# A change to a kernel

A Trainium2 kernel in raw Bass. Each change is traced through the code before it is run; then its result is given, and at the end why.

## The inputs

The reference program's inputs, by name, type and shape:

~~~text
L0_attn_x: float32 [2, 1024, 128]
L0_attn_W_qkv: float32 [384, 128]
L0_attn_b_qkv: float32 [384]
L0_ffn_gate_w: float32 [8, 128]
L0_ffn_experts_gate_up: float32 [8, 352, 128]
L0_ffn_experts_down: float32 [8, 128, 176]
L0_ffn_shared_gate_w: float32 [352, 128]
L0_ffn_shared_up_w: float32 [352, 128]
L0_ffn_shared_down_w: float32 [128, 352]
L0_ffn_shared_expert_gate_w: float32 [1, 128]
L1_attn_wq: float32 [128, 128]
L1_attn_wk: float32 [128, 128]
L1_attn_wv: float32 [128, 128]
L1_attn_wo: float32 [128, 128]
L1_ffn_ln_g: float32 [128]
L1_ffn_ln_b: float32 [128]
L1_ffn_wq: float32 [128, 128]
L1_ffn_wk: float32 [128, 128]
L1_ffn_wv: float32 [128, 128]
L1_ffn_wo: float32 [128, 128]
L1_ffn_gate_w: float32 [8, 128]
L1_ffn_w1: float32 [8, 128, 512]
L1_ffn_b1: float32 [8, 512]
L1_ffn_w2: float32 [8, 512, 128]
L1_ffn_b2: float32 [8, 128]
L2_attn_Wq: float32 [128, 128]
L2_attn_Wk: float32 [128, 128]
L2_attn_Wv: float32 [128, 128]
L2_attn_Wo: float32 [128, 128]
L2_ffn_W_fc: float32 [512, 128]
L2_ffn_ln_w: float32 [512]
L2_ffn_ln_b: float32 [512]
L2_ffn_W_proj: float32 [128, 512]
L3_attn_q_w: float32 [128, 128]
L3_attn_q_b: float32 [128]
L3_attn_k_w: float32 [128, 128]
L3_attn_k_b: float32 [128]
L3_attn_v_w: float32 [128, 128]
L3_attn_v_b: float32 [128]
L3_attn_o_w: float32 [128, 128]
L3_attn_o_b: float32 [128]
L3_attn_ln1_w: float32 [128]
L3_attn_ln1_b: float32 [128]
L3_attn_ln2_w: float32 [128]
L3_attn_ln2_b: float32 [128]
L3_attn_dec_w: float32 [128, 16]
L3_attn_dec_b: float32 [16]
L3_attn_f1_w: float32 [128, 512]
L3_attn_f1_b: float32 [512]
L3_attn_f2_w: float32 [512, 128]
L3_attn_f2_b: float32 [128]
L3_ffn_w1: float32 [512, 128]
L3_ffn_b1: float32 [512]
L3_ffn_w2: float32 [128, 512]
L3_ffn_b2: float32 [128]
~~~

## The kernel

This version passes the check below. Parts that the changes do not touch are left out, as marked.

~~~python
import struct
from collections import namedtuple
from contextlib import ExitStack
import concourse.bass as bass
from concourse import mybir
F32 = mybir.dt.float32
BF16 = mybir.dt.bfloat16
ACT = mybir.ActivationFunctionType
ALU = mybir.AluOpType
AXX = mybir.AxisListType.X
P = 128
D = 128
BATCH, SEQ = 2, 1024
TOKENS = BATCH * SEQ
TILES = TOKENS // P
CHUNK = 512
CHUNKS = TOKENS // CHUNK
TPC = CHUNK // P
# ... lines 19 to 23 left out
PAIRS = WAYS // 2
TAIL = INTER - P
FF = 512
FT = FF // P
TP = 0
# ... lines 29 to 35 left out
    def settle(self, eng, ins):
        self.done(ins)
        eng.wait_ge(self.sem, self.base + self.n)
# ... lines 39 to 41 left out
def macaron(nc, a, out):
    with ExitStack() as ctx:
# ... lines 44 to 47 left out
        def sems(tag, names):
            return Sems(nc, tag, names)
        ps = ctx.enter_context(nc.psum_tensor("ps", [P, 8, 512], F32))[:, :, :]
        x = sb("x", [P, TILES * D])
        xnT = sb("xnT", [P, TOKENS])
        res = sb("res", [P, TILES * D])
        xn = sb("xn", [P, 2, TPC, D])
# ... lines 55 to 58 left out
        shift = sb("shift", [P, CHUNKS, TPC])
        rstd = sb("rstd", [P, CHUNKS, TPC])
        rstd1 = sb("rstd1", [P, CHUNKS, TPC])
# ... lines 62 to 66 left out
        ones = sb("ones", [P, P])
# ... lines 68 to 94 left out
        class Carve:
            def __init__(self):
                self.at = 0
            def __call__(self, n, dt=F32):
                words = n if dt == F32 else n // 2
                view = arena[:, self.at:self.at + words]
                self.at += words
                assert self.at <= ARENA, self.at
                return view if dt == F32 else view.bitcast(dt)
# ... lines 104 to 112 left out
        def col(name, k=0):
            return cols[:, col_at[name] + k:col_at[name] + k + 1]
# ... lines 115 to 118 left out
        def norm_stats(dve, s, t, src, g):
            b = g % CHUNKS
            for n in range(TPC):
                last = nc.vector.bn_stats(stat[:, b, n, :], src(n))
            t.settle(dve, last)
            for n in range(TPC):
                last = nc.vector.bn_aggr(mv[:, b, n, :], stat[:, b, n, :])
            last.then_inc(s.stats, 1)
        def norm_apply(dve, s, src, dst, g):
            b = g % CHUNKS
            dve.wait_ge(s.rstd, g + 1)
            for n in range(TPC):
                last = nc.vector.tensor_scalar(dst(n), src(n), mv[:, b, n, 0:1],
                                               rstd[:, b, n:n + 1], ALU.subtract, ALU.mult)
            return last
        def norm_chunk(dve, s, t, rows_of, ch, g0=0, k0=0):
# ... lines 135 to 153 left out
        def x_rows(ch):
            return lambda n: x[:, ch * CHUNK + n * D:ch * CHUNK + (n + 1) * D]
        def res_rows(ch):
            return lambda n: res[:, ch * CHUNK + n * D:ch * CHUNK + (n + 1) * D]
# ... lines 158 to 160 left out
        def ahead_apply(dve, s, g, after, turned=CHUNKS):
# ... lines 162 to 165 left out
        def norm_gpsimd(pool, s, t, g, double=False):
            if g == 0:
                pool.sem_inc(s.rstd, 1)
                return
            rstd_gpsimd(pool, s, t, g, double)
# ... lines 171 to 184 left out
        def norm_tensor(pe, s, k, bank=TP):
            pe.wait_ge(s.xn, k + 1)
            if k:
                pe.wait_ge(s.xT, k)
            for n in range(TPC):
                last = nc.tensor.transpose(ps[:, bank, n * P:(n + 1) * P], xn[:, k % 2, n, :],
                                           ident[:, :])
            last.then_inc(s.tp, 1)
# ... lines 193 to 195 left out
        RING, FIRST_UP, Y_BANK, GATE = 5, 1, 6, 7
        LAG, HID_RING = 10, 13
        GROUPS = ((0, 1), (1, CHUNKS))
        def moe(tag, after):
# ... lines 200 to 202 left out
            sg = c(3 * CHUNK).rearrange("p (n t) -> p n t", n=3)
# ... lines 204 to 207 left out
            ex = c(TILES * 9).rearrange("p (n e) -> p n e", e=9)
# ... lines 209 to 214 left out
            wd = dram(f"{tag}_w", [CHUNKS, 9, CHUNK])
# ... lines 216 to 237 left out
            def tensor(pe):
                def up(n):
# ... lines 240 to 251 left out
                def down(n):
                    ch, i = divmod(n, ALL_HID)
                    if n == 0:
                        pe.wait_ge(s.shift, 2)
                    if i == 0 and ch:
                        pe.wait_ge(s.ycopy, ch)
                    pe.wait_ge(s.hw, n + 1)
                    nc.tensor.matmul(ps[:, Y_BANK, :], moe_dn[:, i * D:(i + 1) * D],
                                     hid[:, n % HID_RING, :], start=i == 0, stop=i == ALL_HID - 1)\
                        .then_inc(s.dn, 1)
# ... lines 262 to 276 left out
                def turn_logits(g):
                    first, end = GROUPS[g]
                    pe.wait_ge(s.gcopy, end)
                    bank = GATE if g == 0 else Y_BANK
# ... lines 281 to 319 left out
            def scalar(act):
                def copy_turned(ch):
                    act.wait_ge(s.tp, ch + 1)
                    nc.scalar.activation(xnT[:, ch * CHUNK:(ch + 1) * CHUNK], ps[:, TP, :], ACT.Copy)\
                        .then_inc(s.xT, 1)
# ... lines 325 to 375 left out
            def vector(dve):
                t = Tally(s.vec)
                def gating(g):
# ... lines 379 to 381 left out
                    bank = GATE if g == 0 else Y_BANK
# ... lines 383 to 398 left out
                    low = lower.rearrange("p (e f) -> p e f", e=8).unsqueeze(1).to_broadcast([P, m, 8, 8])
# ... lines 400 to 430 left out
                def add(ch):
# ... lines 432 to 460 left out
        def attention(tag, after, hd, full, rope, scale, double):
# ... lines 462 to 695 left out
            def tensor(pe):
                def project(ch, side):
# ... lines 698 to 700 left out
                    banks = proj_banks(ch, side)
# ... lines 702 to 765 left out
                def out_project(ch, n):
# ... lines 767 to 863 left out
                if double:
                    pe.wait_ge(s.x, CHUNKS)
                    xf = xnT.rearrange("p (m t) -> p m t", m=2)
                    def up(e):
                        for f in range(FT):
                            if e:
                                pe.wait_ge(s.gel, 4 * (e - 1) + f + 1)
                            nc.tensor.matmul(ps[:, 2 + f, 0:2 * P], w1[:, e * FF + f * P:e * FF + (f + 1) * P],
                                             xf[:, :, e * P:(e + 1) * P], start=True, stop=True)\
                                .then_inc(s.up, 1)
                    def dn(e):
# ... lines 875 to 892 left out
            def scalar(act):
                act.sem_inc(s.ex, 3)
                act.sem_inc(s.ocp, 1)
                def copy_turned(ch):
                    act.wait_ge(s.tp, ch + 1)
                    t = slice(ch * CHUNK, (ch + 1) * CHUNK)
                    if double:
                        nc.scalar.activation(xnT[:, t], ps[:, TURNED, :], ACT.Identity,
                                             bias=col("ln_b"), scale=col("ln_g")).then_inc(s.xT, 1)
                    else:
                        nc.scalar.activation(xnT[:, t], ps[:, TURNED, :], ACT.Copy).then_inc(s.xT, 1)
# ... lines 904 to 984 left out
                if double:
                    for e in range(EXPERTS):
                        for f in range(FT):
# ... lines 988 to 990 left out
                            nc.scalar.activation(hT2[:, e % 2, f, :], ps[:, 2 + f, 0:2 * P], ACT.Gelu,
                                                 bias=col("b1_l1", FT * e + f)).then_inc(s.gel, 1)
# ... lines 993 to 1064 left out
            def vector(dve):
# ... lines 1066 to 1078 left out
                def rotate(ch, side):
                    tt = slice((ch % 2) * CHUNK, (ch % 2 + 1) * CHUNK)
                    m = ch % 2
                    b0, b1 = proj_banks(ch, side)
# ... lines 1083 to 1168 left out
            return dict(early=table, sync=sync, tensor=tensor, scalar=scalar, gpsimd=gpsimd, vector=vector,
                        sems=s)
        hid2 = sb("hid2", [P, 2 * FT * 2 * P])
        def retention(tag, after):
# ... lines 1173 to 1186 left out
            HEADS = 4 * GROUP
# ... lines 1188 to 1196 left out
            def sync(sp):
                for dst, name in ((tab, "r0_tab"), (blocks, "same"), (one_of, "one_of"),
                                  (place, "place")):
                    sp.dma_start(dst, a[name]).then_inc(s.tab, 16)
# ... lines 1201 to 1292 left out
            def scalar(act):
                def copy_turned(ch):
                    act.wait_ge(s.tp, ch + 1)
                    nc.scalar.activation(xnT[:, ch * CHUNK:(ch + 1) * CHUNK], ps[:, TP, :], ACT.Copy)\
                        .then_inc(s.xT, 1)
# ... lines 1298 to 1309 left out
                def single_heads(w):
# ... lines 1311 to 1314 left out
                    for j in range(GROUP):
                        h = GROUP * g + j
                        last = nc.scalar.activation(qz[:, w % 3, j, :],
                                                    qT[:, ch * CHUNK:(ch + 1) * CHUNK], ACT.Identity,
                                                    bias=one_of[:, HEADS:HEADS + 1],
# ... lines 1320 to 1337 left out
            def vector(dve):
                t = Tally(s.vec)
                norm_chunk(dve, s, t, x_rows, 0)
                for ch in range(CHUNKS):
                    if ch + 1 < CHUNKS:
                        norm_chunk(dve, s, t, x_rows, ch + 1)
                    tt = slice((ch % 2) * CHUNK, (ch % 2 + 1) * CHUNK)
# ... lines 1345 to 1377 left out
                def add(ch):
# ... lines 1379 to 1399 left out
        def ternary_mlp(tag, after):
# ... lines 1401 to 1403 left out
            hT = c(2 * FF).rearrange("p (n f) -> p n f", n=2)
# ... lines 1405 to 1409 left out
            def tensor(pe):
                def up(n):
                    if n >= 2:
                        pe.wait_ge(s.gel, n - 1)
                    nc.tensor.matmul(ps[:, 1 + n % 2, :], xnT[:, n * P:(n + 1) * P], w2fc[:, :],
                                     start=True, stop=True).then_inc(s.up, 1)
                def turn(n):
                    pe.wait_ge(s.hn, n + 1)
                    if n >= 2:
                        pe.wait_ge(s.hT, n - 1)
# ... lines 1420 to 1423 left out
                def down(n):
                    pe.wait_ge(s.hT, n + 1)
                    if n >= 2 * TPC:
                        pe.wait_ge(s.x, n // TPC - 1)
                    for f in range(FT):
                        last = nc.tensor.matmul(ps[:, 5 + n // TPC % 2, n % TPC * P:(n % TPC + 1) * P],
                                                hT[:, n % 2, f * P:(f + 1) * P], w2pj[:, f, :],
                                                start=f == 0, stop=f == FT - 1)
                    last.then_inc(s.y, 1)
                norm_tensor(pe, s, 0)
                norm_tensor(pe, s, 1)
                for n in range(TILES + 3):
                    if n % TPC == 0 and n // TPC + 2 < CHUNKS:
                        norm_tensor(pe, s, n // TPC + 2)
                    if n < TILES:
                        pe.wait_ge(s.xT, n // TPC + 1)
# ... lines 1440 to 1444 left out
            def scalar(act):
                def copy_turned(ch):
                    act.wait_ge(s.tp, ch + 1)
                    nc.scalar.activation(xnT[:, ch * CHUNK:(ch + 1) * CHUNK], ps[:, TP, :], ACT.Copy)\
                        .then_inc(s.xT, 1)
                copy_turned(0)
                copy_turned(1)
                for n in range(TILES + 2):
                    if n % TPC == 0 and n // TPC + 2 < CHUNKS:
                        copy_turned(n // TPC + 2)
                    if n < TILES:
                        act.wait_ge(s.up, n + 1)
                        if n >= 2:
                            act.wait_ge(s.hn, n - 1)
                        nc.scalar.activation(hh[:, n % 2, :], ps[:, 1 + n % 2, :], ACT.Gelu)\
                            .then_inc(s.gel, 1)
                    if n >= 2:
# ... lines 1462 to 1470 left out
                        last.then_inc(s.hT, 1)
# ... lines 1472 to 1484 left out
            def vector(dve):
# ... lines 1486 to 1488 left out
                for n in range(TILES + 1):
                    if n % TPC == 0 and n // TPC + 2 < CHUNKS:
                        norm_chunk(dve, s, t, x_rows, n // TPC + 2)
                    if n < TILES:
                        k = n % 2
                        dve.wait_ge(s.gel, n + 1)
# ... lines 1495 to 1509 left out
            def add(dve, ch):
                dve.wait_ge(s.y, TPC * (ch + 1))
                r = slice(ch * CHUNK, (ch + 1) * CHUNK)
                nc.vector.scalar_tensor_tensor(x[:, r], ps[:, 5 + ch % 2, :], 0.5, x[:, r],
                                               ALU.mult, ALU.add).then_inc(s.x, 1)
            return dict(tensor=tensor, scalar=scalar, gpsimd=gpsimd, vector=vector, sems=s)
        def mlp_tensor(pe, s, w_in, w_out, b_row, hT):
            def up(ch):
                for f in range(FT):
                    if ch:
                        pe.wait_ge(s.gel, 4 * (ch - 1) + f + 1)
                    nc.tensor.matmul(ps[:, 1 + f, :], w_in[:, f * P:(f + 1) * P],
                                     xnT[:, ch * CHUNK:(ch + 1) * CHUNK], start=True, stop=True)\
                        .then_inc(s.up, 1)
            def down(ch):
                pe.wait_ge(s.gel, 4 * ch + 4)
                if ch >= 2:
                    pe.wait_ge(s.x, ch - 1)
                for n in range(TPC):
                    at = ps[:, 5 + ch % 2, n * P:(n + 1) * P]
                    for f in range(FT):
                        nc.tensor.matmul(at, hT[:, ch % 2, f, n * P:(n + 1) * P], w_out[:, f, :],
                                         start=f == 0, stop=False)
                    last = nc.tensor.matmul(at, ones[0:1, :], row(b_row), start=False, stop=True)
                last.then_inc(s.y, 1)
            norm_tensor(pe, s, 0)
            for ch in range(CHUNKS + 1):
                if ch + 1 < CHUNKS:
                    norm_tensor(pe, s, ch + 1)
                if ch < CHUNKS:
                    pe.wait_ge(s.xT, ch + 1)
                    up(ch)
                if ch:
                    down(ch - 1)
        def mlp_gelu(act, s, hT, bias_name, ch):
            for f in range(FT):
                act.wait_ge(s.up, 4 * ch + f + 1)
                if ch >= 2:
# ... lines 1548 to 1554 stand in the diff
            def tensor(pe):
                mlp_tensor(pe, s, w3a, w3b, ROW_L3B2, hT)
            def scalar(act):
                for ch in range(CHUNKS + 1):
                    if ch < CHUNKS:
                        act.wait_ge(s.tp, ch + 1)
                        nc.scalar.activation(xnT[:, ch * CHUNK:(ch + 1) * CHUNK], ps[:, TP, :],
                                             ACT.Copy).then_inc(s.xT, 1)
                    if ch:
                        mlp_gelu(act, s, hT, "l3w_b1", ch - 1)
# ... lines 1565 to 1570 left out
            def vector(dve):
                t = Tally(s.vec)
                norm_chunk(dve, s, t, x_rows, 0)
                norm_chunk(dve, s, t, x_rows, 1)
                for ch in range(CHUNKS):
                    if ch + 2 < CHUNKS:
                        norm_chunk(dve, s, t, x_rows, ch + 2)
                    dve.wait_ge(s.y, ch + 1)
                    r = slice(ch * CHUNK, (ch + 1) * CHUNK)
                    nc.vector.scalar_tensor_tensor(x[:, r], ps[:, 5 + ch % 2, :], 0.5,
                                                   x[:, r], ALU.mult, ALU.add).then_inc(s.x, 1)
                    if ch == 2:
# ... lines 1583 to 1641 stand in the diff
                        pe.wait_ge(s.oT, 1)
                    for h in range(2):
# ... lines 1644 to 1720 stand in the diff
                        last = nc.scalar.activation(res_rows(ch)(n), x_rows(ch)(n), ACT.Identity,
# ... lines 1722 to 1738 stand in the diff
                    outer_gpsimd(pool, s, t, ch)
                    pool.wait_ge(s.rstd1, ch + 1)
                    t.settle(pool, nc.gpsimd.tensor_tensor(shift[:, ch, :], mv[:, ch, :, 0], rstd1[:, ch, :],
# ... lines 1742 to 1781 stand in the diff
                    if item:
                        v = 8 * b + item - 1
                        src = ps[:, 2 * (v % 2):2 * (v % 2) + 2, :].rearrange("p b t -> p (b t)")
                        dve.wait_ge(s.vps, v + 1)
                        nc.vector.scalar_tensor_tensor(src, src, col("l3_vb", item - 1), phk[:, bb],
                                                       ALU.add, ALU.mult).then_inc(s.kv, 1)
                        dve.wait_ge(s.kv, v + 1)
                    else:
                        src = phk[:, bb]
                    if n >= 3:
                        dve.wait_ge(s.acc, n - 2)
                    nc.vector.tensor_tensor_scan(fw[:, n % 3, :], lam[:, bb], src, 0.0,
                                                 ALU.mult, ALU.add).then_inc(s.fw, 1)
                    nc.vector.tensor_tensor_scan(
                        bw[:, n % 3, 0:SEQ - 1][:, ::-1], src[:, 1:SEQ][:, ::-1],
                        lam[:, b * SEQ + 1:(b + 1) * SEQ][:, ::-1], 0.0, ALU.add, ALU.mult)\
                        .then_inc(s.bw, 1)
                def denominators(b):
                    bb = slice(b * SEQ, (b + 1) * SEQ)
                    dve.wait_ge(s.acc, 9 * b + 1)
                    nc.vector.tensor_scalar(oT[:, bb], ps[:, 6:8, :].rearrange("p b t -> p (b t)"),
# ... lines 1803 to 1846 stand in the diff
        gam = cw(8)
        def boot_sync(sp):
            for dst, name in ((x, "x"), (ident, "ident"), (masks, "masks"), (lower, "lower"),
                              (cols[:, 0:n_cols - 4], "cols"), (rows[0:1, :], "rows"), (raw_fc, "fc2"),
                              (raw_pj, "pj2"), (raw_a, "w13"), (raw_b, "w23")):
                sp.dma_start(dst, a[name]).then_inc(boot.const, 16)
            for dst, name in ((moe_gate, "gate0"), (moe_up, "up0"), (moe_dn, "down0")):
                sp.dma_start(dst, a[name]).then_inc(moe_sem, 16)
        NBOOT = 160
        def boot_gpsimd(pool):
            pool.wait_ge(boot.bw, 1)
# ... lines 1858 to 1875 left out
        def boot_vector(dve):
            t = Tally(boot.vec)
            dve.wait_ge(boot.const, NBOOT)
            nc.vector.memset(neghalf[:, :], -0.5).then_inc(boot.bw, 1)
# ... lines 1880 to 1915 left out
            ahead_apply(dve, boot, 0, "single", 0)
        ROOT8 = 1.0 / 8.0 ** 0.5
        layers = [
            (moe, ("m0",)),
            (retention, ("a0",)),
            (moe, ("m1",)),
            (attention, ("f1", 4, True, None, 0.5, True)),
            (attention, ("a1", 8, False, "r1", ROOT8, False)),
            (attention, ("f2", 4, True, None, 0.5, True)),
# ... lines 1925 to 1931 stand in the diff
        last_sems = sems("final", "out")
        def finish_sync(sp):
            sp.dma_start(out.rearrange("(n p) d -> p n d", p=P),
                         x.rearrange("p (n d) -> p n d", d=D)).then_inc(last_sems.out, 16)
            sp.wait_ge(last_sems.out, 16)
        def run(part, ahead=None):
            loaded = [nc.alloc_semaphore(name=f"{ahead}_loaded")] if ahead in WEIGHTS else []
            def sync(sp):
                if "early" in part:
                    part["early"](sp)
                if loaded:
                    total = load_projections(sp, loaded[0], ahead)
                if "sync" in part:
                    part["sync"](sp)
                if loaded:
                    sp.wait_ge(loaded[0], total)
# ... lines 1948 to 1958 left out
            nc.clear_and_free_semaphores(list(part["sems"]) + loaded)
            nc.all_engine_barrier()
        run(dict(sync=boot_sync, tensor=boot_tensor, scalar=boot_scalar, vector=boot_vector,
                 gpsimd=boot_gpsimd, sems=boot))
        for n, (make, args) in enumerate(layers):
            after = None
            if n + 1 < len(layers):
                double = layers[n + 1][0] is lion or layers[n + 1][1][-1] is True
                after = "outer" if double else "single"
            run(make(args[0], after, *args[1:]), layers[n + 1][1][0] if after else None)
        run(dict(sync=finish_sync, sems=last_sems))
def _layout(i):
# ... lines 1971 to 1984 left out
    dn = np.asarray(i["L0_ffn_experts_down"])
    sg, su, sd = (np.asarray(i["L0_ffn_shared_" + n + "_w"]) for n in ("gate", "up", "down"))
# ... lines 1987 to 1989 left out
    up = np.zeros((UPS_, P, D), f)
    down = np.zeros((P, PAIRS * 3, D), f)
# ... lines 1992 to 2036 left out
    for k, by in (("1", by8), ("2", by8), ("f", by4)):
        o["wq" + k], o["wk" + k] = c(o["wq" + k][:, by]), c(o["wk" + k][:, by])
    o["w1_1"] = c(np.asarray(i["L1_ffn_w1"]).transpose(1, 0, 2)).reshape(D, EXPERTS * FF)
    o["w2_1"] = c(np.asarray(i["L1_ffn_w2"]).reshape(EXPERTS, FT, P, D).transpose(2, 0, 1, 3))\
        .reshape(P, EXPERTS * FT * D)
    o["fc2"] = T(i["L2_ffn_W_fc"])
    o["pj2"] = c(np.asarray(i["L2_ffn_W_proj"]).T.reshape(FT, P, D).transpose(1, 0, 2)).reshape(P, FF)
    o["w13"] = T(i["L3_ffn_w1"])
    o["w23"] = c(np.asarray(i["L3_ffn_w2"]).T.reshape(FT, P, D).transpose(1, 0, 2)).reshape(P, FF)
    o["wd3"] = c(np.asarray(i["L3_attn_dec_w"])[:, feat // hd])
# ... lines 2047 to 2053 stand in the diff
    o["sel"] = c(np.stack([same * (e_of == k)[None, :].astype(f) for k in range(8)], 1))
    b = {"b_q": bqkv[:D], "b_qs": bqkv[:D][half_perm], "b_k": bqkv[D:2 * D],
         "b_ks": bqkv[D:2 * D][half_perm], "ln_g": i["L1_ffn_ln_g"], "ln_b": i["L1_ffn_ln_b"]}
    parts = [np.asarray(b[n]).reshape(P, 1) for n in ("b_q", "b_qs", "b_k", "b_ks", "ln_g", "ln_b")]
    parts.append(np.asarray(i["L1_ffn_b1"]).reshape(EXPERTS * FT, P).T)
    for n in ("L3_ffn_b1", "L2_ffn_ln_w", "L2_ffn_ln_b", "L3_attn_f1_b"):
        parts.append(np.asarray(i[n]).reshape(FT, P).T)
    parts += [np.asarray(i[f"L3_attn_{n}_b"]).reshape(P, 1) for n in "qk"]
    parts.append(np.repeat(np.asarray(i["L3_attn_dec_b"]), 8).reshape(P, 1))
    parts.append(np.repeat(np.asarray(i["L3_attn_v_b"]).reshape(16, 8), 8, 0))
# ... lines 2064 to 2068 left out
UPS_ = 6 * PAIRS
# ... lines 2070 to 2084 left out
~~~

## The check

Each version is built for the chip and then run in the instruction-level simulator with its race detector on. The run must end, and the outputs must be finite and agree with the reference within bounds. A version can fail by a data race, a semaphore race, a deadlock, NaN or inf, wrong values, a read of memory that it has not written, or a refusal by the build. The simulator fills memory that was never written with NaN and refuses most reads of bytes that still belong to an earlier tile.

## Change 1, to the kernel above

~~~diff
--- before.py
+++ after.py
@@ -1548,7 +1548,7 @@
                     act.wait_ge(s.y, ch - 1)
                 nc.scalar.activation(hT[:, ch % 2, f, :], ps[:, 1 + f, :], ACT.Gelu,
                                      bias=col(bias_name, f)).then_inc(s.gel, 1)
-        def binary_mlp(tag, after):
+        def binary_mlp(tag, after, loads=None):
             c = Carve()
             hT = c(2 * FT * CHUNK).rearrange("p (n f t) -> p n f t", n=2, f=FT)
             s = sems(tag, "stats rstd xn tp xT vec pool up gel y x")
@@ -1583,59 +1583,81 @@
                         dve.wait_ge(s.x, 1)
                         ahead_stats(dve, s, t, CHUNKS, after)
                         ahead_apply(dve, s, CHUNKS, after)
-            return dict(tensor=tensor, scalar=scalar, gpsimd=gpsimd, vector=vector, sems=s)
+            part = dict(tensor=tensor, scalar=scalar, gpsimd=gpsimd, vector=vector, sems=s)
+            if loads:
+                part["sync"] = loads
+            return part
+        scan_weights = Carve()
+        scan_weights.at = 2 * FT * CHUNK
+        scan_sem = nc.alloc_semaphore(name="scan_weights")
+        wq3, wk3, wo3, wd3 = (scan_weights(D) for _ in range(4))
+        wv3 = scan_weights(8 * D).rearrange("p (e m) -> p e m", e=8)
+        f13 = scan_weights(FF)
+        f23 = scan_weights(FF).rearrange("p (f d) -> p f d", f=FT)
+        sel3 = scan_weights(8 * P).rearrange("p (e m) -> p e m", e=8)
+        same3 = scan_weights(P)
+        bias3 = scan_weights(2 * D).rearrange("p (k d) -> p k d", k=2)
+        SCAN_LOADS = ((wq3, "wq3"), (wk3, "wk3"), (wd3, "wd3"), (wv3, "wv3"), (same3, "same"), (sel3, "sel"),
+                      (wo3, "wo3"), (bias3, "bias3"), (f13, "f13"), (f23, "f23"))
+        def load_scan_weights(sp):
+            for dst, name in SCAN_LOADS:
+                sp.dma_start(dst, a[name]).then_inc(scan_sem, 16)
         def lion(tag, after):
             c = Carve()
-            wq, wk, wo, wd = (c(D) for _ in range(4))
-            wv = c(8 * D).rearrange("p (e m) -> p e m", e=8)
-            f1 = c(FF)
-            f2 = c(FF).rearrange("p (f d) -> p f d", f=FT)
-            sel = c(8 * P).rearrange("p (e m) -> p e m", e=8)
-            same = c(P)
+            hT = c(2 * FT * CHUNK).rearrange("p (n f t) -> p n f t", n=2, f=FT)
+            c.at = scan_weights.at
             phq = c(TOKENS)
             phk = c(TOKENS)
             lam = c(TOKENS)
-            low = c(2 * CHUNK).rearrange("p (n t) -> p n t", n=2)
+            low = c(2 * CHUNKS * CHUNK).rearrange("p (n k t) -> p n k t", n=CHUNKS, k=2)
             fw = c(3 * SEQ).rearrange("p (n t) -> p n t", n=3)
             bw = c(3 * SEQ).rearrange("p (n t) -> p n t", n=3)
             oT = c(TOKENS)
-            rowo = c(2 * D)
-            hT = c(2 * FT * CHUNK).rearrange("p (n f t) -> p n f t", n=2, f=FT)
-            s = sems(tag, "w stats rstd rstd1 shift resid xn tp xT vec pool pj mn ex vps kv fw bw fq bq acc dn oT y r up gel x")
-            def sync(sp):
-                for dst, name in ((wq, "wq3"), (wk, "wk3"), (wv, "wv3"), (wo, "wo3"), (wd, "wd3"),
-                                  (f1, "f13"), (f2, "f23"), (sel, "sel"), (same, "same")):
-                    sp.dma_start(dst, a[name]).then_inc(s.w, 16)
-                sp.dma_start(rowo[0:1, :], a["rows3"]).then_inc(s.w, 16)
-            NW = 160
+            s = sems(tag, "stats rstd rstd1 shift resid xn tp xT vec pool pj mn rl ex sg vps kv fw bw fq bq blast acc dn oT "
+                          "y rb r xr up gel x")
+            Q_BANK, K_BANK, D_BANK = (1, 4, 1, 4), (2, 5, 2, 5), (3, 6, 7, 3)
+            OUT_BANK, UP_BANK, DOWN_BANK = (6, 7, 4, 5), (1, 6, 7, 2), (3, 4)
             def tensor(pe):
-                pe.wait_ge(s.w, NW)
-                norm_tensor(pe, s, 0)
-                for ch in range(CHUNKS):
+                def project(ch):
                     pe.wait_ge(s.xT, ch + 1)
                     t = slice(ch * CHUNK, (ch + 1) * CHUNK)
-                    for k, w in enumerate((wq, wk, wd)):
-                        if ch:
-                            pe.wait_ge(s.ex, 3 * (ch - 1) + k + 1)
-                        nc.tensor.matmul(ps[:, 1 + k, :], w, xnT[:, t], start=True, stop=True)\
+                    for k, (w, bank) in enumerate(((wq3, Q_BANK[ch]), (wk3, K_BANK[ch]))):
+                        if ch >= 2:
+                            pe.wait_ge(s.ex, 2 * (ch - 2) + k + 1)
+                        nc.tensor.matmul(ps[:, bank, :], w, xnT[:, t], start=True, stop=True)\
                             .then_inc(s.pj, 1)
-                    if ch + 1 < CHUNKS:
-                        norm_tensor(pe, s, ch + 1)
+                    if ch == 3:
+                        pe.wait_ge(s.sg, 1)
+                    nc.tensor.matmul(ps[:, D_BANK[ch], :], wd3, xnT[:, t], start=True, stop=True)\
+                        .then_inc(s.pj, 1)
                 def value(n):
                     b, e = divmod(n, 8)
+                    if n == 0:
+                        pe.wait_ge(s.xT, CHUNKS)
+                        pe.wait_ge(s.ex, 5)
+                        pe.wait_ge(s.rl, 1)
+                    if n == 1:
+                        pe.wait_ge(s.ex, 6)
+                        pe.wait_ge(s.rl, 2)
+                        pe.wait_ge(s.sg, CHUNKS)
                     if n >= 2:
                         pe.wait_ge(s.bw, (n - 2) // 8 * 9 + (n - 2) % 8 + 2)
                     for h in range(2):
                         last = nc.tensor.matmul(ps[:, 2 * (n % 2) + h, :],
-                                                wv[:, e, :],
+                                                wv3[:, e, :],
                                                 xnT[:, b * SEQ + h * CHUNK:b * SEQ + (h + 1) * CHUNK],
                                                 start=True, stop=True)
                     last.then_inc(s.vps, 1)
                 def gather(n):
                     b, item = divmod(n, 9)
                     e = item - 1 if item else 8
-                    w = sel[:, e, :] if e < 8 else same
+                    w = sel3[:, e, :] if e < 8 else same3
                     pe.wait_ge(s.fq, n + 1)
+                    if n == 0:
+                        pe.wait_ge(s.sg, 3)
+                    if n == 1:
+                        pe.wait_ge(s.ex, 8)
+                        pe.wait_ge(s.rl, 4)
                     if b and e == 8:
                         pe.wait_ge(s.dn, 1)
                     if b and e == 0:
@@ -1644,77 +1666,128 @@
                         nc.tensor.matmul(ps[:, (4 if e < 8 else 6) + h, :], w,
                                          fw[:, n % 3, h * CHUNK:(h + 1) * CHUNK],
                                          start=e in (0, 8), stop=False, skip_group_check=True)
-                    pe.wait_ge(s.bq, n + 1)
+                    if n < 17:
+                        pe.wait_ge(s.bq, n + 1)
+                    else:
+                        pe.wait_ge(s.blast, 1)
                     for h in range(2):
                         last = nc.tensor.matmul(ps[:, (4 if e < 8 else 6) + h, :], w,
                                                 bw[:, n % 3, h * CHUNK:(h + 1) * CHUNK],
                                                 start=False, stop=e in (7, 8), skip_group_check=True)
                     last.then_inc(s.acc, 1)
-                pe.wait_ge(s.ex, 3 * CHUNKS)
+                def out_project(ch):
+                    pe.wait_ge(s.oT, (1, 1, 2, 3)[ch])
+                    if ch < 2:
+                        pe.wait_ge(s.dn, 2)
+                    for n in range(TPC):
+                        t = slice(ch * CHUNK + n * P, ch * CHUNK + (n + 1) * P)
+                        last = nc.tensor.matmul(ps[:, OUT_BANK[ch], n * P:(n + 1) * P], oT[:, t], wo3,
+                                                start=True, stop=True)
+                    last.then_inc(s.y, 1)
+                def up(ch, f):
+                    if ch:
+                        pe.wait_ge(s.gel, 4 * (ch - 1) + f + 1)
+                    elif f in (1, 2):
+                        pe.wait_ge(s.r, f)
+                    elif f == 3:
+                        pe.wait_ge(s.bw, 18)
+                    if f == 0:
+                        pe.wait_ge(s.xT, CHUNKS + ch + 1)
+                    nc.tensor.matmul(ps[:, UP_BANK[f], :], f13[:, f * P:(f + 1) * P],
+                                     xnT[:, ch * CHUNK:(ch + 1) * CHUNK], start=True, stop=True)\
+                        .then_inc(s.up, 1)
+                def down(k):
+                    pe.wait_ge(s.gel, 4 * k + 4)
+                    if k == 1:
+                        pe.wait_ge(s.r, 3)
+                    if k >= 2:
+                        pe.wait_ge(s.x, k - 1)
+                    for n in range(TPC):
+                        at = ps[:, DOWN_BANK[k % 2], n * P:(n + 1) * P]
+                        for f in range(FT):
+                            last = nc.tensor.matmul(at, hT[:, k % 2, f, n * P:(n + 1) * P], f23[:, f, :],
+                                                    start=f == 0, stop=f == FT - 1)
+                    last.then_inc(s.y, 1)
+                norm_tensor(pe, s, 0)
+                pe.wait_ge(scan_sem, 16 * len(SCAN_LOADS))
+                for ch in range(CHUNKS):
+                    project(ch)
+                    if ch + 1 < CHUNKS:
+                        norm_tensor(pe, s, ch + 1)
                 value(0)
                 value(1)
                 nv = 2
-                for n in range(18):
+                for n in range(17):
                     if n % 9 and nv < 16:
                         value(nv)
                         nv += 1
                     gather(n)
-                for ch in range(CHUNKS):
-                    if ch % 2 == 0:
-                        pe.wait_ge(s.oT, ch // 2 + 1)
-                    if ch >= 2:
-                        pe.wait_ge(s.r, ch - 1)
-                    for n in range(TPC):
-                        t = slice(ch * CHUNK + n * P, ch * CHUNK + (n + 1) * P)
-                        at = ps[:, 2 + ch % 2, n * P:(n + 1) * P]
-                        nc.tensor.matmul(at, oT[:, t], wo, start=True, stop=False)
-                        last = nc.tensor.matmul(at, ones[0:1, :], rowo[0:1, 0:D], start=False, stop=True)
-                    last.then_inc(s.y, 1)
+                    if n == 12:
+                        out_project(0)
+                        out_project(1)
+                pe.wait_ge(s.bw, 17)
                 norm_tensor(pe, s, CHUNKS)
-                for ch in range(CHUNKS + 1):
-                    if ch + 1 < CHUNKS:
-                        norm_tensor(pe, s, CHUNKS + ch + 1)
-                    if ch < CHUNKS:
-                        pe.wait_ge(s.xT, CHUNKS + ch + 1)
-                        for f in range(FT):
-                            if ch:
-                                pe.wait_ge(s.gel, 4 * (ch - 1) + f + 1)
-                            nc.tensor.matmul(ps[:, 1 + f, :], f1[:, f * P:(f + 1) * P],
-                                             xnT[:, ch * CHUNK:(ch + 1) * CHUNK], start=True, stop=True)\
-                                .then_inc(s.up, 1)
-                    if ch:
-                        k = ch - 1
-                        pe.wait_ge(s.gel, 4 * k + 4)
-                        if k >= 2:
-                            pe.wait_ge(s.x, k - 1)
-                        for n in range(TPC):
-                            at = ps[:, 5 + k % 2, n * P:(n + 1) * P]
-                            for f in range(FT):
-                                nc.tensor.matmul(at, hT[:, k % 2, f, n * P:(n + 1) * P], f2[:, f, :],
-                                                 start=f == 0, stop=False)
-                            last = nc.tensor.matmul(at, ones[0:1, :], rowo[0:1, D:2 * D], start=False,
-                                                    stop=True)
-                        last.then_inc(s.y, 1)
+                for f in range(3):
+                    up(0, f)
+                norm_tensor(pe, s, CHUNKS + 1)
+                gather(17)
+                up(0, 3)
+                for f in range(3):
+                    up(1, f)
+                out_project(2)
+                out_project(3)
+                up(1, 3)
+                down(0)
+                norm_tensor(pe, s, CHUNKS + 2)
+                down(1)
+                norm_tensor(pe, s, CHUNKS + 3)
+                for ch in range(2, CHUNKS):
+                    for f in range(FT):
+                        up(ch, f)
+                for ch in range(2, CHUNKS):
+                    down(ch)
             def scalar(act):
                 def copy_turned(k, gain, offset):
                     act.wait_ge(s.tp, k + 1)
                     t = slice(k % CHUNKS * CHUNK, (k % CHUNKS + 1) * CHUNK)
                     nc.scalar.activation(xnT[:, t], ps[:, TP, :], ACT.Identity, bias=col(offset),
                                          scale=col(gain)).then_inc(s.xT, 1)
-                copy_turned(0, "l3_g1", "l3_o1")
-                for ch in range(CHUNKS):
+                def exponent(ch, k):
                     t = slice(ch * CHUNK, (ch + 1) * CHUNK)
-                    for k, dst in enumerate((phq, phk, lam)):
-                        if k < 2:
-                            act.wait_ge(s.mn, 2 * ch + k + 1)
-                            nc.scalar.activation(dst[:, t], ps[:, 1 + k, :], ACT.Exp,
-                                                 bias=col(("l3_qb", "l3_kb")[k])).then_inc(s.ex, 1)
-                        else:
-                            act.wait_ge(s.pj, 3 * ch + 3)
-                            nc.scalar.activation(dst[:, t], ps[:, 3, :], ACT.Sigmoid,
-                                                 bias=col("l3_db")).then_inc(s.ex, 1)
-                    if ch + 1 < CHUNKS:
-                        copy_turned(ch + 1, "l3_g1", "l3_o1")
+                    if ch < 2:
+                        act.wait_ge(s.mn, 2 * ch + k + 1)
+                    else:
+                        act.wait_ge(s.pj, 3 * ch + k + 1)
+                    nc.scalar.activation((phq, phk)[k][:, t], ps[:, (Q_BANK, K_BANK)[k][ch], :], ACT.Exp,
+                                         bias=col(("l3_qb", "l3_kb")[k])).then_inc(s.ex, 1)
+                def positive(ch, k):
+                    nc.scalar.activation(low[:, ch, k, :], ps[:, (Q_BANK, K_BANK)[k][ch], :], ACT.Relu,
+                                         bias=col(("l3_qb", "l3_kb")[k])).then_inc(s.rl, 1)
+                def decay(ch):
+                    act.wait_ge(s.pj, 3 * ch + 3)
+                    nc.scalar.activation(lam[:, ch * CHUNK:(ch + 1) * CHUNK], ps[:, D_BANK[ch], :],
+                                         ACT.Sigmoid, bias=col("l3_db")).then_inc(s.sg, 1)
+                def gelu(ch, f):
+                    act.wait_ge(s.up, 4 * ch + f + 1)
+                    if ch >= 2:
+                        act.wait_ge(s.y, CHUNKS + ch - 1)
+                    nc.scalar.activation(hT[:, ch % 2, f, :], ps[:, UP_BANK[f], :], ACT.Gelu,
+                                         bias=col("l3_f1b", f)).then_inc(s.gel, 1)
+                for ch in range(2):
+                    copy_turned(ch, "l3_g1", "l3_o1")
+                    exponent(ch, 0)
+                    exponent(ch, 1)
+                copy_turned(2, "l3_g1", "l3_o1")
+                decay(0)
+                decay(1)
+                for ch in range(2, CHUNKS):
+                    for k in range(2):
+                        exponent(ch, k)
+                        positive(ch, k)
+                    if ch == 2:
+                        copy_turned(3, "l3_g1", "l3_o1")
+                decay(2)
+                decay(3)
                 for ch in range(CHUNKS):
                     act.wait_ge(s.shift, ch + 1)
                     for n in range(TPC):
@@ -1722,17 +1795,27 @@
                                                     bias=shift[:, ch, n:n + 1], scale=rstd1[:, ch, n:n + 1])
                     last.then_inc(s.resid, 1)
                 copy_turned(CHUNKS, "l3_g2", "l3_o2")
-                for ch in range(CHUNKS):
-                    if ch + 1 < CHUNKS:
-                        copy_turned(CHUNKS + ch + 1, "l3_g2", "l3_o2")
+                for f in range(3):
+                    gelu(0, f)
+                copy_turned(CHUNKS + 1, "l3_g2", "l3_o2")
+                gelu(0, 3)
+                for f in range(FT):
+                    gelu(1, f)
+                copy_turned(CHUNKS + 2, "l3_g2", "l3_o2")
+                copy_turned(CHUNKS + 3, "l3_g2", "l3_o2")
+                for ch in range(2, CHUNKS):
                     for f in range(FT):
-                        act.wait_ge(s.up, 4 * ch + f + 1)
-                        if ch >= 2:
-                            act.wait_ge(s.y, CHUNKS + ch - 1)
-                        nc.scalar.activation(hT[:, ch % 2, f, :], ps[:, 1 + f, :], ACT.Gelu,
-                                             bias=col("l3_f1b", f)).then_inc(s.gel, 1)
+                        gelu(ch, f)
             def gpsimd(pool):
                 t = Tally(s.pool)
+                def add_bias(to, k, ch):
+                    at = to[:, ch * CHUNK:(ch + 1) * CHUNK].rearrange("p (n d) -> p n d", n=TPC)
+                    return nc.gpsimd.tensor_tensor(at, at, bias3[:, k, :].unsqueeze(1).to_broadcast([P, TPC, D]),
+                                                   ALU.add)
+                def add_residual(ch):
+                    r = slice(ch * CHUNK, (ch + 1) * CHUNK)
+                    pool.wait_ge(s.r, ch + 1)
+                    nc.gpsimd.tensor_tensor(x[:, r], x[:, r], res[:, r], ALU.add).then_inc(s.xr, 1)
                 for ch in range(CHUNKS):
                     norm_gpsimd(pool, s, t, ch, True)
                 for ch in range(CHUNKS):
@@ -1742,40 +1825,66 @@
                                                            ALU.mult))
                     nc.gpsimd.tensor_scalar(shift[:, ch, :], shift[:, ch, :], -1.0, None, ALU.mult)\
                         .then_inc(s.shift, 1)
+                pool.wait_ge(scan_sem, 16 * len(SCAN_LOADS))
                 for n in range(18):
                     bb = slice(n // 9 * SEQ, (n // 9 + 1) * SEQ)
                     pool.wait_ge(s.fw, n + 1)
                     nc.gpsimd.tensor_tensor(fw[:, n % 3, :], fw[:, n % 3, :], phq[:, bb], ALU.mult)\
                         .then_inc(s.fq, 1)
-                    pool.wait_ge(s.bw, n + 1)
-                    nc.gpsimd.tensor_tensor(bw[:, n % 3, :], bw[:, n % 3, :], phq[:, bb], ALU.mult)\
-                        .then_inc(s.bq, 1)
-                for ch in range(CHUNKS):
-                    norm_gpsimd(pool, s, t, CHUNKS + ch)
+                    if n < 17:
+                        pool.wait_ge(s.bw, n + 1)
+                        nc.gpsimd.tensor_tensor(bw[:, n % 3, :], bw[:, n % 3, :], phq[:, bb], ALU.mult)\
+                            .then_inc(s.bq, 1)
+                    if 2 <= n < 2 + CHUNKS:
+                        pool.wait_ge(s.resid, n - 1)
+                        add_bias(res, 0, n - 2).then_inc(s.rb, 1)
+                    if 2 + CHUNKS <= n < 2 + 2 * CHUNKS:
+                        last = add_bias(x, 1, n - 2 - CHUNKS)
+                        if n == 1 + 2 * CHUNKS:
+                            t.settle(pool, last)
+                    if n == 13:
+                        norm_gpsimd(pool, s, t, CHUNKS)
+                        norm_gpsimd(pool, s, t, CHUNKS + 1)
+                    if n in (15, 16):
+                        add_residual(n - 15)
+                norm_gpsimd(pool, s, t, CHUNKS + 2)
+                norm_gpsimd(pool, s, t, CHUNKS + 3)
+                add_residual(2)
+                add_residual(3)
                 if after:
                     rstd_gpsimd(pool, s, t, 2 * CHUNKS, after == "outer")
             def vector(dve):
                 t = Tally(s.vec)
+                def positive(ch, k):
+                    dve.wait_ge(s.pj, 3 * ch + k + 1)
+                    nc.vector.tensor_scalar(low[:, ch, k, :], ps[:, (Q_BANK, K_BANK)[k][ch], :],
+                                            col(("l3_qb", "l3_kb")[k]), 0.0, ALU.add, ALU.max)\
+                        .then_inc(s.mn, 1)
+                def feature(ch, k):
+                    tt = slice(ch * CHUNK, (ch + 1) * CHUNK)
+                    dst = (phq, phk)[k]
+                    dve.wait_ge(s.ex, 2 * ch + k + 1)
+                    if ch >= 2:
+                        dve.wait_ge(s.rl, 2 * (ch - 2) + k + 1)
+                    return nc.vector.scalar_tensor_tensor(dst[:, tt], dst[:, tt], 1.0, low[:, ch, k, :],
+                                                          ALU.min, ALU.add)
+                def decay(ch):
+                    tt = slice(ch * CHUNK, (ch + 1) * CHUNK)
+                    dve.wait_ge(s.sg, ch + 1)
+                    return nc.vector.tensor_scalar(lam[:, tt], lam[:, tt], 1e-8, None, ALU.max)
                 norm_chunk(dve, s, t, x_rows, 0)
                 norm_chunk(dve, s, t, x_rows, 1)
-                for ch in range(CHUNKS):
-                    tt = slice(ch * CHUNK, (ch + 1) * CHUNK)
-                    for k, b in enumerate(("l3_qb", "l3_kb")):
-                        dve.wait_ge(s.pj, 3 * ch + k + 1)
-                        nc.vector.tensor_scalar(low[:, k, :], ps[:, 1 + k, :], col(b), 0.0, ALU.add,
-                                                ALU.max).then_inc(s.mn, 1)
-                    for k, dst in enumerate((phq, phk)):
-                        dve.wait_ge(s.ex, 3 * ch + k + 1)
-                        last = nc.vector.scalar_tensor_tensor(dst[:, tt], dst[:, tt], 1.0,
-                                                              low[:, k, :], ALU.min, ALU.add)
-                    if ch + 2 < CHUNKS:
-                        norm_chunk(dve, s, t, x_rows, ch + 2)
-                    dve.wait_ge(s.ex, 3 * ch + 3)
-                    t.settle(dve, nc.vector.tensor_scalar(lam[:, tt], lam[:, tt], 1e-8, None,
-                                                          ALU.max))
+                for ch in range(2):
+                    positive(ch, 0)
+                    positive(ch, 1)
+                    feature(ch, 0)
+                    feature(ch, 1)
+                    norm_chunk(dve, s, t, x_rows, ch + 2)
                 nc.vector.memset(bw[:, 0, SEQ - 1:SEQ], 0.0)
                 nc.vector.memset(bw[:, 1, SEQ - 1:SEQ], 0.0)
-                t.settle(dve, nc.vector.memset(bw[:, 2, SEQ - 1:SEQ], 0.0))
+                nc.vector.memset(bw[:, 2, SEQ - 1:SEQ], 0.0)
+                decay(0)
+                t.settle(dve, decay(1))
                 def scans(n):
                     b, item = divmod(n, 9)
                     bb = slice(b * SEQ, (b + 1) * SEQ)
@@ -1803,44 +1912,64 @@
                                             1e-6, None, ALU.max).then_inc(s.dn, 1)
                     dve.wait_ge(s.dn, b + 1)
                     t.settle(dve, nc.vector.reciprocal(oT[:, bb], oT[:, bb]))
-                def quotients(b):
-                    bb = slice(b * SEQ, (b + 1) * SEQ)
-                    dve.wait_ge(s.acc, 9 * b + 9)
-                    nc.vector.tensor_tensor(oT[:, bb], oT[:, bb],
-                                            ps[:, 4:6, :].rearrange("p b t -> p (b t)"),
+                def quotients(tt, banks, n):
+                    dve.wait_ge(s.acc, n)
+                    nc.vector.tensor_tensor(oT[:, tt], oT[:, tt], ps[:, banks, :].rearrange("p b t -> p (b t)"),
                                             ALU.mult).then_inc(s.oT, 1)
+                def add_out(ch):
+                    r = slice(ch * CHUNK, (ch + 1) * CHUNK)
+                    dve.wait_ge(s.y, ch + 1)
+                    dve.wait_ge(s.rb, ch + 1)
+                    nc.vector.tensor_tensor(res[:, r], res[:, r], ps[:, OUT_BANK[ch], :], ALU.add)\
+                        .then_inc(s.r, 1)
+                    dve.wait_ge(s.r, ch + 1)
+                    norm_stats(dve, s, t, res_rows(ch), CHUNKS + ch)
+                def second_norm(ch):
+                    k = CHUNKS + ch
+                    dve.wait_ge(s.tp, k - 1)
+                    norm_apply(dve, s, res_rows(ch), lambda n: xn[:, k % 2, n, :], k).then_inc(s.xn, 1)
                 for n in range(18):
                     scans(n)
+                    if n == 0:
+                        feature(2, 0)
+                        feature(2, 1)
+                    if n == 1:
+                        feature(3, 0)
+                        feature(3, 1)
+                    if n == 3:
+                        decay(2)
+                        t.settle(dve, decay(3))
                     if n == 9:
-                        quotients(0)
+                        quotients(slice(0, SEQ), slice(4, 6), 9)
                     if n % 9 == 2:
                         denominators(n // 9)
-                quotients(1)
+                    if n == 13:
+                        add_out(0)
+                        add_out(1)
+                    if n == 14:
+                        second_norm(0)
+                        second_norm(1)
+                dve.wait_ge(s.bw, 18)
+                nc.vector.tensor_tensor(bw[:, 17 % 3, :], bw[:, 17 % 3, :], phq[:, SEQ:2 * SEQ], ALU.mult)\
+                    .then_inc(s.blast, 1)
+                quotients(slice(2 * CHUNK, 3 * CHUNK), slice(4, 5), 18)
+                quotients(slice(3 * CHUNK, 4 * CHUNK), slice(5, 6), 18)
+                add_out(2)
+                add_out(3)
+                second_norm(2)
+                second_norm(3)
                 for ch in range(CHUNKS):
+                    dve.wait_ge(s.y, CHUNKS + ch + 1)
+                    dve.wait_ge(s.xr, ch + 1)
                     r = slice(ch * CHUNK, (ch + 1) * CHUNK)
-                    dve.wait_ge(s.y, ch + 1)
-                    dve.wait_ge(s.resid, ch + 1)
-                    nc.vector.tensor_tensor(res[:, r], res[:, r], ps[:, 2 + ch % 2, :], ALU.add)\
-                        .then_inc(s.r, 1)
-                dve.wait_ge(s.r, CHUNKS)
-                for ch in range(CHUNKS):
-                    r = slice(ch * CHUNK, (ch + 1) * CHUNK)
-                    last = nc.vector.tensor_tensor(x[:, r], x[:, r], res[:, r], ALU.add)
-                t.settle(dve, last)
-                norm_chunk(dve, s, t, res_rows, 0, CHUNKS, CHUNKS)
-                norm_chunk(dve, s, t, res_rows, 1, CHUNKS, CHUNKS)
-                for ch in range(CHUNKS):
-                    if ch + 2 < CHUNKS:
-                        norm_chunk(dve, s, t, res_rows, ch + 2, CHUNKS, CHUNKS)
-                    dve.wait_ge(s.y, CHUNKS + ch + 1)
-                    r = slice(ch * CHUNK, (ch + 1) * CHUNK)
-                    nc.vector.tensor_tensor(x[:, r], x[:, r], ps[:, 5 + ch % 2, :], ALU.add)\
+                    nc.vector.tensor_tensor(x[:, r], x[:, r], ps[:, DOWN_BANK[ch % 2], :], ALU.add)\
                         .then_inc(s.x, 1)
-                    if ch == 2:
+                    if ch == 1:
                         dve.wait_ge(s.x, 1)
                         ahead_stats(dve, s, t, 2 * CHUNKS, after)
+                    if ch == 2:
                         ahead_apply(dve, s, 2 * CHUNKS, after, 2 * CHUNKS)
-            return dict(sync=sync, tensor=tensor, scalar=scalar, gpsimd=gpsimd, vector=vector, sems=s)
+            return dict(tensor=tensor, scalar=scalar, gpsimd=gpsimd, vector=vector, sems=s)
         cw = Carve()
         raw_fc, raw_pj, raw_a, raw_b = (cw(FF) for _ in range(4))
         tmp_v, tmp_s = cw(FF), cw(FF)
@@ -1925,7 +2054,7 @@
             (ternary_mlp, ("t1",)),
             (attention, ("a2", 8, False, "r2", ROOT8, False)),
             (ternary_mlp, ("t2",)),
-            (binary_mlp, ("b1",)),
+            (binary_mlp, ("b1", load_scan_weights)),
             (lion, ("l3",)),
             (binary_mlp, ("b2",)),
         ]
@@ -2047,7 +2176,7 @@
     o["wv3"] = c(np.stack([o["wv3"][:, feat // hd * hd + k] for k in range(hd)], 1))
     o["f13"] = c(np.asarray(i["L3_attn_f1_w"]))
     o["f23"] = c(np.asarray(i["L3_attn_f2_w"]).reshape(FT, P, D).transpose(1, 0, 2))
-    o["rows3"] = np.concatenate([np.asarray(i["L3_attn_o_b"]), np.asarray(i["L3_attn_f2_b"])])[None]
+    o["bias3"] = np.tile(np.stack([np.asarray(i["L3_attn_o_b"]), np.asarray(i["L3_attn_f2_b"])])[None], (P, 1, 1))
     h_of, e_of = feat // hd, feat % hd
     same = (h_of[:, None] == h_of[None, :]).astype(f)
     o["same"] = same
~~~

### Trace

1. Hunks in order.
- `binary_mlp` gains `loads`, stored as `part["sync"]`. Ten weight views move to a `Carve` starting at word 4096, guarded by the long-lived `scan_sem`.
- `lion` gets a new arena layout, `low` per chunk, new bank tables, and semaphores `rl sg blast rb xr`.
- PE is rescheduled: `project`, `out_project`, `up`, `down`, and `gather(17)` held back.
- ACT has new `exponent/positive/decay/gelu`.
- Pool adds the biases and the residual.
- DVE has new `feature/decay/add_out/second_norm`, split `quotients`, and does the last bw product itself.
- The `layers` entry for b1 gains an argument. Host `rows3` becomes `bias3`.

2. Does the call plumbing hold? `make(args[0], after, *args[1:])` gives `binary_mlp("b1", "outer", load_scan_weights)`. While t2 runs, `layers[n + 1][1][-1] is True` compares a function with True and gives False, hence "single". `run` calls `part["sync"](sp)`. b2 has no loads.

3. Can the early loads hit live bytes? b1 carves only `hT`, 2*4*512 = 4096 words, and the loads start at word 4096. t2 is behind a barrier. `lion` puts `hT` at 0..4096 and then sets `c.at = scan_weights.at`, so nothing overlaps. `scan_sem` is not among `part["sems"]`, so it is not cleared. Ten loads of 16 make 160, the exact total waited for by PE and by Pool. The DMA page's warning about intermediate values does not bite, because only the full total is used.

4. Space. The weights are 512+1024+512+512+1024+128+256 = 3968, ending at 8064. The three feature arrays reach 14208, `low` 18304, fw/bw 24448, `oT` 26496. The old layout ended at 23424. `ARENA` is in left-out lines, so the total cannot be formed against it; this stays an unseen risk.

5. `bias3` on the host is a stack (2,128), with `[None]`, tiled to [128,2,128], and the destination is [P,2,D]. `add_bias` broadcasts [P,1,D] to [P,4,128], all in SBUF, so the Pool operand is legal.

6. Projection banks. ch0 uses 1,2,3; ch1 4,5,6; ch2 1,2,7; ch3 4,5,3. For ch2, PE waits ex 1 and 2. Those exponents waited for mn 1 and 2, so the DVE readers of banks 1,2 are also finished. ch3 waits ex 3,4 and sg 1 (`decay(0)`, bank 3). In ch0,1 the DVE and ACT reads of a bank are chained by mn. In ch2,3 both reads are on ACT.

7. Can this start deadlock? ACT runs copy 0, ex 1,2, copy 1, ex 3,4, copy 2, decays 0,1 (pj 3,6), ex5 rl1 ex6 rl2, copy 3, ex7 rl3 ex8 rl4, then decays 2,3 (pj 9,12). From chunk 2 on ACT waits only for pj, so `feature(2,0)` after `scans(0)` on DVE blocks nobody upstream. DVE `norm_chunk(2)` comes after pj 2 and ex 2, which PE and ACT reach with mn 1 and 2, and DVE gives those before it waits for ex. The inside of `norm_chunk` is left out.

8. Handover to values and gathers. `value(0)` writes banks 0,1: xT 4 frees 0; ex 5 and rl 1 free 1. `value(1)` writes 2,3: ex 6, rl 2 and sg 4. `gather(0)` writes 6,7: sg 3 covers `decay(1)` and `decay(2)`. `gather(1)` writes 4,5: ex 8, rl 4. Each last reader is covered.

9. Features of batch 1: are they visible before use? DVE writes phq/phk chunks 2,3 at n=0,1 and lam at n=3, followed by `t.settle(dve, decay(3))`. The first batch 1 scan is n=9. Pool reads phq[1024:] after fw 10, an increment of a later DVE instruction in a strict FIFO. For batch 0, `t.settle(dve, decay(1))` covers features, memsets and lam.

10. Middle trip, n=12,13. PE `gather(12)` needs fq/bq 13 from scans(12). `out_project(0)` and `(1)` then need oT 1 (n=9) and dn 2 (n=11), and overwrite banks 6,7, whose reader `denominators(1)` is dn 2. DVE `scans(13)` has v=11 and needs vps 12, given at PE n=11, and acc 11. `add_out(0)` needs y 1 and rb 1. Pool supplied rb 1..4 at n=2..5 after resid 1..4. Pool at n=13 waits for stats from `add_out`, whose inputs need only Pool's n=12. No cycle.

11. n=14: `second_norm(0)` has k=4 and waits tp 3, freeing xn slot 0 (used by k=2), and rstd 5. `second_norm(1)` waits tp 4 and rstd 6. mv is ordered through stats and rstd. Do the new stats race with Pool's use of mv for `shift`? shift, resid, rb is the chain that `add_out` waits on, so no.

12. PE tail. `value(15)` at n=15 waits bw 16. v=14 lives in banks 0,1 and is read by scans(16), bw 17. `pe.wait_ge(s.bw, 17)` precedes `norm_tensor(4)` on bank 0 and `up(0,0)` on bank 1. `up(0,1)` and `up(0,2)` use 6,7 after r 1,2. `up(0,3)` uses bank 2 after bw 18, which also frees bank 3. None of these touches the open accumulation in 4,5, so the PSUM page's rule that first_mm clears a whole bank does not harm `gather(17)`, which has start=False.

13. Last item. Pool skips bq for n=17; DVE waits bw 18 itself, multiplies slot 2, and increments `blast`. PE waits fq 18 and blast 1. The bw last column is the memset zero. Before `gather(17)` PE needs only bw 17, xn 5,6, xT 5, r 1,2: all reachable without it.

14. Afterwards: acc 18, then quotient on bank 4 (oT 2) and bank 5 (oT 3). `out_project(2)` rewrites 4 after oT 2, `(3)` rewrites 5 after oT 3. `down(0)` uses bank 3 and gives y 5. `down(1)` uses bank 4 after r 3 and gives y 6. `down(2)` waits x 1, `down(3)` x 2. gelu(2,*) waits y 5, gelu(3,*) y 6, matching hT slots. up(3,f) waits gel 9+f; gelu(2,f) needs only up and y 5. ACT copies 6,7 need tp 7,8, and PE's norm_tensor(6) needs xn 7, from DVE `second_norm(2)` with tp 5 and rstd 7. Pool gives that after its loop. It closes.

15. xnT reuse: copy 4 follows tp 5, later in PE order than every value matmul. PE matmuls complete in program order, so the overwrite is safe.

16. x and res. Pool adds the f2 bias to x at n=6..9, after resid 4, when ACT has read all of x. The last is settled at n == 9. `add_residual` waits r, DVE's final add waits xr. The sum is x + res + bias + down, as before. The o bias reaches res before `add_out` by rb. `ahead_stats` at ch==1 waits x 1, and its mv block 0 was last read by `second_norm(0)`; Pool's `rstd_gpsimd` follows `add_residual(3)`, which needs only r 4.

17. Weighing. No printed access is left unordered and no count fails to be met. The riskiest new access is `up(0,0)` and `norm_tensor(4)` over banks 0,1 while scans(17) still runs. `pe.wait_ge(s.bw, 17)` closes it, and scans(17) uses banks 2,3. The remaining exposure is the unseen `ARENA` bound and the left-out `norm_chunk` and `ahead_*` bodies. The forecast is that the version passes.

Verdict before the run: it passes the check (chance of passing: 82 in 100).

### Result

The version passed the check. It also gave the right result on a Trainium2 chip.

## Why change 1 passed

A near version failed with a semaphore race:

~~~text
SemaphoreRace: DVE (I-36447) increments semaphore 123:l3_bq from 17 to 18 and is not ordered after PE (I-35792)'s wait for it >= 16, which can be met by Pool (I-36181) (incremented it to 16) and also by this update: on hardware the wait may pass after either.
~~~

From that version to this one:

~~~diff
--- before.py
+++ after.py
@@ -1614,5 +1614,5 @@
             bw = c(3 * SEQ).rearrange("p (n t) -> p n t", n=3)
             oT = c(TOKENS)
-            s = sems(tag, "stats rstd rstd1 shift resid xn tp xT vec pool pj mn rl ex sg vps kv fw bw fq bq acc dn oT "
+            s = sems(tag, "stats rstd rstd1 shift resid xn tp xT vec pool pj mn rl ex sg vps kv fw bw fq bq blast acc dn oT "
                           "y rb r xr up gel x")
             Q_BANK, K_BANK, D_BANK = (1, 4, 1, 4), (2, 5, 2, 5), (3, 6, 7, 3)
@@ -1667,5 +1667,8 @@
                                          fw[:, n % 3, h * CHUNK:(h + 1) * CHUNK],
                                          start=e in (0, 8), stop=False, skip_group_check=True)
-                    pe.wait_ge(s.bq, n + 1)
+                    if n < 17:
+                        pe.wait_ge(s.bq, n + 1)
+                    else:
+                        pe.wait_ge(s.blast, 1)
                     for h in range(2):
                         last = nc.tensor.matmul(ps[:, (4 if e < 8 else 6) + h, :], w,
@@ -1949,5 +1952,5 @@
                 dve.wait_ge(s.bw, 18)
                 nc.vector.tensor_tensor(bw[:, 17 % 3, :], bw[:, 17 % 3, :], phq[:, SEQ:2 * SEQ], ALU.mult)\
-                    .then_inc(s.bq, 1)
+                    .then_inc(s.blast, 1)
                 quotients(slice(2 * CHUNK, 3 * CHUNK), slice(4, 5), 18)
                 quotients(slice(3 * CHUNK, 4 * CHUNK), slice(5, 6), 18)
~~~

The fragile place is the last backward product. Pool stops at `if n < 17:`, and DVE computes item 17 itself, so two engines produce what `gather` consumes.

In the near version DVE signalled this with `.then_inc(s.bq, 1)`. Before it, DVE needs vps 16 for `scans(17)` and acc 15. PE gives both before the `pe.wait_ge(s.bq, n + 1)` in `gather(15)`, a wait for 16. DVE also waits `dve.wait_ge(s.bw, 18)`, which is its own increment. Nothing in this chain orders DVE's increment after PE's wait or after Pool's increment to 16. The message names exactly that: DVE takes l3_bq from 17 to 18, and PE's wait for at least 16 could be met by Pool's increment or by DVE's. On hardware DVE's count could stand in for a Pool product not yet finished.

Now `.then_inc(s.blast, 1)` gives DVE its own semaphore and `pe.wait_ge(s.blast, 1)` in the else branch is its only wait. `s.bq` has Pool as its sole incrementer, with 17 increments and waits up to 17. The deciding rule behind the message is this: where one engine's increment is meant to meet a wait, another engine's increment of the same semaphore that could also meet it must be ordered after that wait or after the increments that the wait counts. The version passed in the simulator and on the chip.

The trace in hindsight. The forecast was right. Step 13 came nearest: it sets out Pool's skip, DVE's `blast` increment and PE's wait. It treats them only as reachability and data, and never asks what would follow if both engines incremented one semaphore, so the risk shown by the near run was passed over. Steps 12 and 14 recount correctly: bw 17 frees banks 0,1, bw 18 frees bank 2, and the y counts are 5 and 6. Step 7 overstates one point: from chunk 2 on ACT waits not only for pj, since `copy_turned(3, "l3_g1", "l3_o1")` also waits for tp 4. That count comes from `norm_chunk` of chunk 3, which DVE issues before its scans, so the conclusion stands. Steps 4 and 7 rested on the left-out `ARENA` and `norm_chunk`, and step 16 touched the left-out `ahead_stats`. The pass settles that the build accepts the arena size and that the left-out bodies bring no fault the check finds.

To carry over. When one item of a loop's work moves to another engine, check whether its increment shares a semaphore with the first engine's, and whether, for every earlier wait on that semaphore, it is ordered after the wait or after the increments that the wait counts; if not, give it that order or a semaphore of its own.
